# Modulated normalisation, block-masked projection, gated residuals and LoRA SwiGLU feed-forward

A Trainium2 kernel in raw Bass, and a series of changes to it. Each change is traced through the code, then its result is given.

The kernel normalises and modulates the rows of two batches, multiplies them by a block-masked weight, adds a gated residual, and then runs a LoRA-merged feed-forward over 11 hidden tiles. Large products are taken from high and low parts, so `attend` adds three products into each PSUM bank. Each engine has its own instruction stream: the tensor engine transposes and multiplies, the scalar and vector engines normalise, modulate and empty PSUM, and the pool engine computes roots and low parts. The eight PSUM banks (`acc[0]` to `acc[3]`, `up_a`, `up_b` and two `side` banks) are reused for transposes, mask sums, modulation vectors and gates. Counting semaphores alone order the engines, and tables such as `CENTRED`, `NORMS_ACT` and `NORMS_DVE` hold the counts to wait for.

## The inputs

The reference program's inputs, by name, type and shape:

~~~text
L0_attn_data: float32 [2, 512, 512]
L0_attn_mask: int32 [512, 512]
L0_attn_weight: float32 [512, 512]
L0_attn_bias: float32 [512]
L0_ffn_w1: float32 [1376, 512]
L0_ffn_w3: float32 [1376, 512]
L0_ffn_w2: float32 [512, 1376]
L0_ffn_lora_A1: float32 [16, 512]
L0_ffn_lora_B1: float32 [1376, 16]
L0_ffn_lora_A3: float32 [16, 512]
L0_ffn_lora_B3: float32 [1376, 16]
L0_ffn_lora_A2: float32 [16, 1376]
L0_ffn_lora_B2: float32 [512, 16]
L0_c: float32 [2, 512]
L0_wmod: float32 [512, 3072]
~~~

## The kernel

This version passes the check below. Parts that the changes do not touch are left out, as marked.

~~~python
from contextlib import ExitStack
import numpy as np
import concourse.bass as bass
from concourse import mybir
P = 128
ALU = mybir.AluOpType
ACT = mybir.ActivationFunctionType
AX = mybir.AxisListType
F32 = mybir.dt.float32
F32R = mybir.dt.float32r
I32 = mybir.dt.int32
B, S, D, HID, R = 2, 512, 512, 1376, 16
BLOCK = 32
SCALING = 32.0 / 16.0
EPS = 1e-05
GATE_MIN = 0.25
KT = D // P
T = S // P
TILES = B * T
NORMS = 2 * TILES
HT = -(-HID // P)
WIDTH = [min(P, HID - j * P) for j in range(HT)]
NB = D // BLOCK
HALF = D // 2
SLOTS = 4
EARLY_TILES = 2
WARM_MATMULS = 28
RANKS = 4 * R
QUAD = 32
SHIFT_A, SCALE_A, GATE_A, SHIFT_F, SCALE_F, GATE_F = range(6)
# ... lines 31 to 34 left out
LORA_COLS = LORA_A2 + A2_COLS
LORA_FIRST, LORA_EARLY = 2, 4
LORA_CUTS = [(LORA_B13, LORA_B13 + 3 * P), (LORA_A13, LORA_A2), (LORA_A2, LORA_A2 + P), (LORA_B2, LORA_B13),
             (LORA_B13 + 3 * P, LORA_A13), (LORA_A2 + P, LORA_COLS)]
LORA_A = (1, 2, 5)
BLOCK_ONES, KEEP_B, KEEP_A = 0, P, P + 1
HALF_ON = P + 2
KEEP_BIAS = P + 4
IDENT = P + 6
MOD_C = IDENT + P
CONST_COLS = MOD_C + B * KT
PASSES = [(0, 0), (1, 0), (0, 1), (1, 1)]
CHUNKS = 12
LOW_DVE = (8, 9, 10, 11)
WHOLE_DVE = (4, 5, 6, 7, 9, 11)
X1_POOL = (4, 5, 6, 7)
TURN_BANKS = (1, 0, 2, 3)
GATE_COPIES = T
CENTRED = {0: 2, 1: 2, 4: 4, 5: 4, 8: 6, 9: 6, 10: 8}
NORMS_ACT = (2, 4, 7)
NORMS_DVE = (2, 4, 5)
X2_POOL = (0, 1, 2)
STEP_TURN = {3: 0, 4: 1, 5: 2, 6: 3}
MERGES = [("merge", r) for r in range(3 * HT)]
FIRST_MERGES = 2
FILL_H = 2
def side_jobs():
    jobs = [MERGES[2]]
    for s in range(HT):
        jobs += MERGES[3 * (s + 1):3 * (s + 2)]
        if s in STEP_TURN:
            jobs.append(("turn", STEP_TURN[s]))
    return jobs
SIDE_JOBS = side_jobs()
SIDE = {job: n for n, job in enumerate(SIDE_JOBS)}
def build(nc, x, mask, weight, bias, ffn, lora, wmod, consts, out):
# ... lines 71 to 73 left out
    with ExitStack() as ctx:
        def sb(name, shape, dt=F32, at=ctx):
            return at.enter_context(nc.sbuf_tensor(name, shape, dt))
        def sem(name):
            return ctx.enter_context(nc.semaphore(name))
# ... lines 79 to 130 left out
        acc = [ctx.enter_context(nc.psum_tensor(f"acc{t}", [P, D], F32)) for t in range(T)]
        up_a = ctx.enter_context(nc.psum_tensor("up_a", [P, S], F32))
        up_b = ctx.enter_context(nc.psum_tensor("up_b", [P, S], F32))
        side = [ctx.enter_context(nc.psum_tensor(f"side{n}", [P, 512], F32)) for n in range(2)]
# ... lines 135 to 159 left out
        wa_high_ready = sem("wa_high_ready")
        wa_ready = sem("wa_ready")
        mod_out = sem("mod_out")
        mod_rows_ready = sem("mod_rows_ready")
        cols_out = sem("cols_out")
        cols_ready = sem("cols_ready")
        gate_out = sem("gate_out")
        gate_abs_ready = sem("gate_abs_ready")
        gate_sign_ready = sem("gate_sign_ready")
        gates_ready = sem("gates_ready")
        spread_out = sem("spread_out")
        gate_row_ready = sem("gate_row_ready")
        gate_row_loaded = [sem(f"gate_row_loaded{b}") for b in range(B)]
        stats_ready = sem("stats_ready")
        moments_ready = sem("moments_ready")
        exponent_ready = sem("exponent_ready")
        variance_ready = sem("variance_ready")
        rstd_ready = sem("rstd_ready")
        centre_ready = sem("centre_ready")
        normed = sem("normed")
        normed_by_act = sem("normed_by_act")
        turned = sem("turned")
        h_ready = sem("h_ready")
        h_by_dve = sem("h_by_dve")
        high_ready = sem("high_ready")
# ... lines 185 to 210 left out
        def f32(ap):
            return ap.bitcast(F32)
# ... lines 213 to 217 left out
                return src, up_hi[j][:, half], up_lo[j][:, half]
            return raw[0:WIDTH[j], r % SLOTS], down_hi[j][0:WIDTH[j]], down_lo[j][0:WIDTH[j]]
        def lora_place(n):
            lo, hi = LORA_CUTS[n]
            return lora_raw[:, lo:hi]
        front = [up_a, up_b, *side]
        def turn_bank(q):
            i, k = divmod(q, KT)
            return (acc[k], acc[TURN_BANKS[k]], (up_a, up_b, *side)[k])[i]
        def attn_bank(b, t):
            return acc[t] if b else front[t]
        def mask_bank(k):
            return acc[1] if k >= 2 else side[0]
        def mod_out_at(second, f):
            if second:
                return up_a[:, f * P:(f + 1) * P]
            return acc[0][:, 2 * P:3 * P] if f else up_b[:, 0:P]
        def cols_at(second, f):
            if second:
                return up_a[:, HALF + f * P:HALF + (f + 1) * P]
            return acc[0][:, 3 * P:4 * P] if f else up_a[:, 0:P]
        def mods_done(q):
            i, k = divmod(q, KT)
            return 3 if PASSES[i][1] else 1 + k // 2
        def merge_bank(r):
            return side[r] if r < FIRST_MERGES else side[SIDE[("merge", r)] % 2]
        def whole_place(q):
            return {2 * KT - 2: g, 2 * KT - 1: gate_row}[q][:] if q in (2 * KT - 2, 2 * KT - 1) else hbuf[:, q % 2]
        def low_done(q):
            by_dve = sum(n in LOW_DVE for n in range(q + 1))
            return (low_by_dve, by_dve) if q in LOW_DVE else (low_by_pool, q + 1 - by_dve)
        def h_done(q):
            by_dve = sum(n in WHOLE_DVE for n in range(q + 1))
            return (h_by_dve, by_dve) if q in WHOLE_DVE else (h_ready, q + 1 - by_dve)
        def x1_done(n):
            by_pool = sum(m in X1_POOL for m in range(n + 1))
            return (x1_by_pool, by_pool) if n in X1_POOL else (x1_by_dve, n + 1 - by_pool)
        def x2_done(n):
            by_pool = sum(m in X2_POOL for m in range(n + 1))
            return (x2_by_pool, by_pool) if n in X2_POOL else (x2_by_dve, n + 1 - by_pool)
        def gate_rows_out(n):
            return (acc[0][:, P:2 * P], front[1][:, 0:P])[n]
        block = ctx.enter_context(nc.Block())
        @block.sync
        def _(sp):
            def load_x(b):
                for t in range(T):
                    sp.dma_start(xt[:, b, t], x_rows[b, :, t]).then_inc(x_loaded[b][t], 16)
            def load_attention(k):
                sp.dma_start(mask_sb[:, k], mask[:, k]).then_inc(mask_loaded[k], 16)
                sp.dma_start(wa[:, k], weight[:, k]).then_inc(wa_loaded[k], 16)
            def load_lora(n):
                lo, hi = LORA_CUTS[n]
                sp.dma_start(lora_place(n), lora[:, lo:hi]).then_inc(lora_loaded[n], 16)
            def load_mod(lo, hi, loaded):
                sp.dma_start(wmod_sb[:, :, lo * D:hi * D], wmod_rows[:, :, lo * D:hi * D]).then_inc(loaded, 16)
            def load_first_mod(f):
                at = slice(f * D, (f + 1) * D)
                sp.dma_start(wmod_sb[:, :, at], wmod_rows[:, :, at]).then_inc(wmod_a_loaded[f], 16)
            load_x(0)
            sp.dma_start(mask_sb[:, 0], mask[:, 0]).then_inc(mask_loaded[0], 16)
            load_first_mod(0)
            sp.dma_start(wa[:, 0], weight[:, 0]).then_inc(wa_loaded[0], 16)
            load_attention(1)
            load_first_mod(1)
            load_attention(2)
            load_attention(3)
            load_mod(GATE_A, SHIFT_F, wmod_ga_loaded)
            load_x(1)
            for n in range(LORA_FIRST):
                load_lora(n)
            load_mod(SHIFT_F, GATE_F, wmod_f_loaded)
            for r in range(3 * HT):
                if r == 2:
                    load_mod(GATE_F, GATE_F + 1, wmod_gf_loaded)
                    for n in range(LORA_FIRST, len(LORA_CUTS)):
                        load_lora(n)
                if r >= SLOTS:
                    sp.wait_ge(w_ready, r - SLOTS + 1)
                sp.dma_start(raw[:, r % SLOTS], ffn[r]).then_inc(raw_loaded[r % SLOTS], 16)
            sp.wait_ge(gates_ready, 2)
            sp.wait_ge(*low_done(2 * KT - 1))
            sp.wait_ge(*low_done(CHUNKS + T - 1))
# ... lines 301 to 311 left out
        def _(pool):
# ... lines 313 to 315 left out
            nc.gpsimd.memset(f32(ones[:]), 1.0).then_inc(ones_ready, 1)
            def root(n, count):
                pool.wait_ge(moments_ready, n + count)
                at = slice(n, n + count)
                nc.gpsimd.tensor_scalar(rstd[:, at], moments[:, at, 1], EPS, None, ALU.add
                                        ).then_inc(variance_ready, count)
                pool.wait_ge(variance_ready, n + count)
                nc.gpsimd.tensor_tensor(rstd[:, at], rstd[:, at], exponent[:, 0:count], ALU.pow
                                        ).then_inc(rstd_ready, count)
            def low(q):
                i, k = divmod(q, KT)
                b, _ = PASSES[i]
                pool.wait_ge(high_ready, q + 1)
                if q < CHUNKS:
                    pool.wait_ge(*h_done(q))
                    src, tile = whole_place(q), (slice(None), k)
                else:
                    src = work[:, k].rearrange("p (k s) -> p k s", k=KT)
                    tile = (slice(None), slice(None), slice(k * P, (k + 1) * P))
                nc.gpsimd.tensor_tensor(ht_lo[b][tile], src, f32(ht_hi[b][tile]), ALU.subtract
                                        ).then_inc(low_by_pool, 1)
            def spread(j):
                w = WIDTH[j]
                pool.wait_ge(parts_ready, 1 if j < 3 else len(LORA_CUTS))
                pool.wait_ge(half_on_ready, 1)
                if j:
                    pool.wait_ge(merge_out, 3 * (j - 1) + 2)
                for n in range(2):
                    nc.gpsimd.tensor_scalar(b13[:, n, 0:w],
                                            f32(parts[:, LORA_B13 + j * P:LORA_B13 + j * P + w]),
                                            half_on[:, n:n + 1], None, ALU.mult).then_inc(b13_ready, 1)
            def add_x1(n):
                b, t = divmod(n, T)
                pool.wait_ge(attn_gated, n + 1)
                nc.gpsimd.tensor_tensor(xt[:, b, t], mid[n % T], xt[:, b, t], ALU.add).then_inc(x1_by_pool, 1)
            def add_x2(n):
                b, t = divmod(n, T)
                pool.wait_ge(down_gated, n + 1)
                nc.gpsimd.tensor_tensor(xt[:, b, t], raw[:, t], xt[:, b, t], ALU.add).then_inc(x2_by_pool, 1)
            def gate_weight(j):
                w = WIDTH[j]
                dst = gated_sum[j % 2][0:w]
                pool.wait_ge(gate_row_loaded[1], 16 * KT)
                pool.wait_ge(w_ready, 3 * j + 3)
                if j >= 2:
                    pool.wait_ge(gated_low_ready, j - 1)
                nc.gpsimd.tensor_tensor(dst, f32(down_hi[j][0:w]), f32(down_lo[j][0:w]), ALU.add
                                        ).then_inc(down_summed, 1)
                pool.wait_ge(down_summed, j + 1)
                nc.gpsimd.tensor_tensor(dst, dst, gate_row_f[1][0:w], ALU.mult).then_inc(down_weight_gated, 1)
            def gated_low(j):
                w = WIDTH[j]
                pool.wait_ge(gated_high_ready, j + 1)
                nc.gpsimd.tensor_tensor(down_lo[j][0:w], gated_sum[j % 2][0:w], f32(down_hi[j][0:w]), ALU.subtract
                                        ).then_inc(gated_low_ready, 1)
            def masked_weight_low(k):
                pool.wait_ge(wa_high_ready, k + 1)
                nc.gpsimd.tensor_tensor(wa_lo[k][:], wa[:, k], f32(wa_hi[k][:]), ALU.subtract).then_inc(wa_ready, 1)
            pool.wait_ge(ones_ready, 1)
            pool.wait_ge(exponent_ready, 1)
            root(0, 2)
            root(2, 2)
            pool.wait_ge(rstd_ready, 4)
            masked_weight_low(0)
            low(0)
            masked_weight_low(1)
            low(1)
            masked_weight_low(2)
            low(2)
            masked_weight_low(3)
            low(3)
            root(T, 2)
            root(T + 2, 2)
            spread(0)
            low(KT)
            low(KT + 1)
            low(KT + 2)
            low(KT + 3)
            root(2 * T, 2)
            root(2 * T + 2, 2)
            spread(1)
            for n in range(T, TILES):
                add_x1(n)
            spread(2)
            spread(3)
# ... lines 401 to 423 left out
        def _(act):
            act.dma_start(const[:], consts).then_inc(const_loaded, 16)
            act.wait_ge(bias_cleared, 1)
            for q in range(P // QUAD):
                act.dma_start(bias_raw[q * QUAD:q * QUAD + 2], bias).then_inc(bias_loaded, 16)
            act.wait_ge(const_loaded, 16)
            act.wait_ge(silu_c_cleared, 1)
            nc.scalar.activation(silu_c[:, :, 0:B], const[:, MOD_C:MOD_C + B * KT].rearrange("p (k b) -> p k b", b=B),
                                 ACT.Silu).then_inc(silu_c_ready, 1)
            def bias_high():
                act.wait_ge(bias_loaded, 16 * (P // QUAD))
                nc.scalar.activation(bias_parts[:], bias_raw[:], ACT.Copy).then_inc(bias_high_ready, 1)
            def first_mod_evacuate(f):
                act.wait_ge(mod_out, 1 + f)
                nc.scalar.activation(mod_rows[:, 0, f * P:(f + 1) * P], mod_out_at(0, f), ACT.Copy
                                     ).then_inc(mod_rows_ready, 1)
            def mod_evacuate():
                act.wait_ge(mod_out, 3)
                nc.scalar.activation(mod_rows[:, 1], up_a[:, 0:HALF], ACT.Copy).then_inc(mod_rows_ready, 1)
            def norm(n):
                i, t = divmod(n, T)
                act.wait_ge(centre_ready, CENTRED[n])
                if i:
                    act.wait_ge(turned, KT * i)
                nc.scalar.activation(work[:, t], xt[:, PASSES[i][0], t], ACT.Identity, bias=centre[:, n:n + 1],
                                     scale=rstd[:, n:n + 1]).then_inc(normed_by_act, 1)
            def columns_of(q):
                i, k = divmod(q, KT)
                b, second = PASSES[i]
                return shift[:, second, k, b:b + 1], one_plus[:, second, k, b:b + 1]
            def high(q):
                i, k = divmod(q, KT)
                b, second = PASSES[i]
                act.wait_ge(turned, q + 1)
                if second:
                    act.wait_ge(attn_out, T * (b + 1))
                act.wait_ge(cols_ready, mods_done(q))
                bias_col, scale = columns_of(q)
                nc.scalar.activation(ht_hi[b][:, k], turn_bank(q)[:], ACT.Identity, bias=bias_col, scale=scale
                                     ).then_inc(high_ready, 1)
            def whole(q):
                act.wait_ge(high_ready, q + 1)
                if q >= 2:
                    act.wait_ge(*low_done(q - 2))
                bias_col, scale = columns_of(q)
                nc.scalar.activation(whole_place(q), turn_bank(q)[:], ACT.Identity, bias=bias_col, scale=scale
                                     ).then_inc(h_ready, 1)
            def modulate_tile(t):
                b, second = PASSES[3]
                act.wait_ge(turned, CHUNKS + t + 1)
                act.wait_ge(cols_ready, 3)
                src = side[SIDE[("turn", t)] % 2]
                for k in range(KT):
                    last = nc.scalar.activation(
                        work[:, t, k * P:(k + 1) * P], src[:, k * P:(k + 1) * P], ACT.Identity,
                        bias=shift[:, second, k, b:b + 1], scale=one_plus[:, second, k, b:b + 1])
                last.then_inc(h_ready, 1)
                act.wait_ge(*h_done(CHUNKS + t))
                act.wait_ge(attn_out, TILES)
                nc.scalar.activation(ht_hi[b][:, :, t * P:(t + 1) * P], work[:, t].rearrange("p (k s) -> p k s", k=KT),
                                     ACT.Copy).then_inc(high_ready, 1)
            def weight_high(r):
                act.wait_ge(merged, r + 1)
                src, dst, _ = weight_parts(r)
                nc.scalar.activation(dst, src, ACT.Copy).then_inc(w_high_ready, 1)
            def gated_high(j):
                w = WIDTH[j]
                act.wait_ge(h1_out, j + 3)
                act.wait_ge(down_weight_gated, j + 1)
                nc.scalar.activation(down_hi[j][0:w], gated_sum[j % 2][0:w], ACT.Copy).then_inc(gated_high_ready, 1)
            def gate_size(n):
                act.wait_ge(gate_out, n + 1)
                if n:
                    act.wait_ge(gates_ready, 1)
                nc.scalar.activation(gate_abs[:], gate_rows_out(n), ACT.Abs, scale=2.0
                                     ).then_inc(gate_abs_ready, 1)
            def lora_high(n):
                lo, hi = LORA_CUTS[n]
                act.wait_ge(lora_loaded[n], 16)
                nc.scalar.activation(parts[:, lo:hi], lora_place(n), ACT.Copy).then_inc(parts_high_ready, 1)
            def masked_weight_high(k):
                act.wait_ge(wa_masked, k + 1)
                nc.scalar.activation(wa_hi[k][:], wa[:, k], ACT.Copy).then_inc(wa_high_ready, 1)
            bias_high()
            norm(0)
            norm(1)
            first_mod_evacuate(0)
            masked_weight_high(0)
            high(0)
            whole(0)
            masked_weight_high(1)
            high(1)
            whole(1)
            first_mod_evacuate(1)
            masked_weight_high(2)
            high(2)
            whole(2)
            masked_weight_high(3)
            high(3)
            whole(3)
            gate_size(0)
            norm(T)
            norm(T + 1)
            lora_high(0)
            high(4)
            high(5)
            high(6)
            high(7)
            for n in range(1, len(LORA_CUTS)):
                lora_high(n)
            mod_evacuate()
            norm(2 * T)
            norm(2 * T + 1)
            gate_size(1)
            norm(2 * T + 2)
            weight_high(0)
            weight_high(1)
# ... lines 541 to 547 left out
            for s in range(B * HT):
                w = WIDTH[s % HT]
                more = s + 1 < HT
                act.wait_ge(h1_out, s + 1)
                if s:
                    act.wait_ge(g_low_ready, s)
                nc.scalar.activation(g[0:w], up_a[0:w], ACT.Silu).then_inc(silu_ready, 1)
                if more:
                    weight_high(3 * (s + 1))
                    weight_high(3 * (s + 1) + 1)
                if HT <= s < B * HT - 1:
                    gated_high(s - HT)
                act.wait_ge(g_ready, s + 1)
                nc.scalar.activation(g_hi[s % 2][0:w], g[0:w], ACT.Copy).then_inc(g_high_ready, 1)
                if more:
                    weight_high(3 * (s + 1) + 2)
# ... lines 564 to 568 left out
        def _(dve):
            nc.vector.memset(f32(ht_lo[1][:, 0]), 1.0).then_inc(warm_ready, 1)
            def moment(n):
                i, t = divmod(n, T)
                b, second = PASSES[i]
                if second:
                    dve.wait_ge(*x1_done(T * b + t))
                else:
                    dve.wait_ge(x_loaded[b][t], 16)
                if n >= 2:
                    dve.wait_ge(moments_ready, n - 1)
                nc.vector.bn_stats(stats[:, n % 2], xt[:, b, t]).then_inc(stats_ready, 1)
                dve.wait_ge(stats_ready, n + 1)
                nc.vector.bn_aggr(moments[:, n], stats[:, n % 2]).then_inc(moments_ready, 1)
            def norm(n):
                i, t = divmod(n, T)
                b, _ = PASSES[i]
                dve.wait_ge(rstd_ready, n + 1)
                if i:
                    dve.wait_ge(turned, KT * i)
                nc.vector.tensor_scalar(work[:, t], xt[:, b, t], moments[:, n, 0:1], rstd[:, n:n + 1],
                                        ALU.subtract, ALU.mult).then_inc(normed, 1)
            def centres(n):
                dve.wait_ge(rstd_ready, n + 2)
                at = slice(n, n + 2)
                nc.vector.scalar_tensor_tensor(centre[:, at], moments[:, at, 0], -1.0, rstd[:, at],
                                               ALU.mult, ALU.mult).then_inc(centre_ready, 2)
            def low(q):
                i, k = divmod(q, KT)
                b, _ = PASSES[i]
                dve.wait_ge(high_ready, q + 1)
                dve.wait_ge(*h_done(q))
                nc.vector.tensor_tensor(ht_lo[b][:, k], whole_place(q), f32(ht_hi[b][:, k]), ALU.subtract
                                        ).then_inc(low_by_dve, 1)
            def whole(q):
                i, k = divmod(q, KT)
                b, second = PASSES[i]
                dve.wait_ge(high_ready, q + 1)
                dve.wait_ge(cols_ready, mods_done(q))
                if q not in (2 * KT - 2, 2 * KT - 1):
                    dve.wait_ge(*low_done(q - 2))
                nc.vector.tensor_scalar(whole_place(q), turn_bank(q)[:], one_plus[:, second, k, b:b + 1],
                                        shift[:, second, k, b:b + 1], ALU.mult, ALU.add).then_inc(h_by_dve, 1)
            def first_columns(f):
                dve.wait_ge(cols_out, 1 + f)
                src = cols_at(0, f).rearrange("p (v c b) -> p v c b", v=2, c=2)
                ks = slice(2 * f, 2 * f + 2)
                nc.vector.tensor_copy(shift[:, 0, ks], src[:, 0, :, 0:B])
                nc.vector.tensor_scalar(one_plus[:, 0, ks], src[:, 1, :, 0:B], 1.0, None, ALU.add
                                        ).then_inc(cols_ready, 1)
            def columns():
# ... lines 620 to 622 left out
                nc.vector.tensor_scalar(one_plus[:, 1].rearrange("p (f c) b -> p f c b", f=2),
                                        src[:, 1, :, :, 0:B], 1.0, None, ALU.add).then_inc(cols_ready, 1)
            def mask_sum(k):
                dve.wait_ge(mask_loaded[k], 16)
                nc.vector.tensor_reduce(mask_part[:, k * NB:(k + 1) * NB],
                                        mask_sb[:, k].rearrange("p (n c) -> p n c", c=BLOCK),
                                        AX.X, ALU.add).then_inc(mask_summed, 1)
            def mask_on(k):
                blocks = slice(k * NB, (k + 1) * NB)
                dve.wait_ge(mask_out, k + 1)
                nc.vector.tensor_scalar(block_on[:, blocks], mask_bank(k)[:, blocks], 0.0, None, ALU.is_gt
                                        ).then_inc(block_on_ready, 1)
            def mask_weight(k):
                blocks = slice(k * NB, (k + 1) * NB)
                dve.wait_ge(block_on_ready, k + 1)
                dve.wait_ge(wa_loaded[k], 16)
                tile = wa[:, k].rearrange("p (n c) -> p n c", c=BLOCK)
                nc.vector.tensor_tensor(tile, tile, block_on[:, blocks].unsqueeze(2).broadcast_to([P, NB, BLOCK]),
                                        ALU.mult).then_inc(wa_masked, 1)
            def gates_of(n):
                dst = (gates_a, gates_f)[n]
                dve.wait_ge(gate_abs_ready, n + 1)
                nc.vector.tensor_scalar(dst[:], gate_rows_out(n), 0.0, -0.5, ALU.is_ge, ALU.add
                                        ).then_inc(gate_sign_ready, 1)
                dve.wait_ge(gate_sign_ready, n + 1)
                nc.vector.scalar_tensor_tensor(dst[:], gate_abs[:], 2 * GATE_MIN, dst[:], ALU.max, ALU.mult
                                               ).then_inc(gates_ready, 1)
            def gate_copy(q):
                dve.wait_ge(spread_out, 1)
                dve.wait_ge(block_on_ready, KT)
                src = acc[q][:, 2 * P:(2 + B) * P].rearrange("p (b n) -> p b n", b=B)
                nc.vector.tensor_copy(mask_sb[:, 0:B, q * P:(q + 1) * P].bitcast(F32), src
                                     ).then_inc(gate_row_ready, 1)
            def lora_part(n):
                lo, hi = LORA_CUTS[n]
                keep = KEEP_A if n in LORA_A else KEEP_B
                dve.wait_ge(parts_high_ready, n + 1)
                nc.vector.scalar_tensor_tensor(parts[:, lo:hi], f32(parts[:, lo:hi]), const[:, keep:keep + 1],
                                               lora_place(n), ALU.mult, ALU.add).then_inc(parts_ready, 1)
            def bias_part():
                dve.wait_ge(bias_high_ready, 1)
                nc.vector.scalar_tensor_tensor(bias_parts[:], f32(bias_parts[:]), const[:, KEEP_BIAS:KEEP_BIAS + 1],
                                               bias_raw[:], ALU.mult, ALU.add).then_inc(bias_ready, 1)
            def attn_gate(n):
                b, t = divmod(n, T)
                dve.wait_ge(attn_out, n + 1)
                dve.wait_ge(gate_row_ready, GATE_COPIES)
                if b:
                    dve.wait_ge(*x1_done(n - T))
                nc.vector.tensor_tensor(mid[n % T], attn_bank(b, t)[:], gate_row_a[b], ALU.mult).then_inc(attn_gated, 1)
            def add_x1(n):
                b, t = divmod(n, T)
                dve.wait_ge(attn_gated, n + 1)
                nc.vector.tensor_tensor(xt[:, b, t], mid[n % T], xt[:, b, t], ALU.add).then_inc(x1_by_dve, 1)
            def merge(r):
                src, _, _ = weight_parts(r)
                rows = WIDTH[r // 3] if r % 3 == 2 else P
                cols = D if r % 3 == 2 else KT * WIDTH[r // 3]
                dve.wait_ge(raw_loaded[r % SLOTS], 16 * (r // SLOTS + 1))
                dve.wait_ge(merge_out, r + 1)
                w = raw[0:rows, r % SLOTS, 0:cols]
                nc.vector.scalar_tensor_tensor(w, merge_bank(r)[0:rows, 0:cols], SCALING, w,
                                               ALU.mult, ALU.add).then_inc(merged, 1)
            def weight_low(r):
                src, high, low_part = weight_parts(r)
                dve.wait_ge(w_high_ready, r + 1)
                nc.vector.tensor_tensor(low_part, src, f32(high), ALU.subtract).then_inc(w_ready, 1)
            def down_end(n):
                b, t = divmod(n, T)
                dve.wait_ge(down_out, n + 1)
                if b:
                    nc.vector.tensor_tensor(xt[:, b, t], acc[t][:], xt[:, b, t], ALU.add).then_inc(x2_by_dve, 1)
                    return
                dve.wait_ge(gate_row_loaded[b], 16 * KT)
                nc.vector.tensor_tensor(raw[:, t], acc[t][:], gate_row_f[b][:], ALU.mult).then_inc(down_gated, 1)
                if n in X2_POOL:
                    return
# ... lines 700 to 708 left out
            bias_part()
            mask_sum(0)
            norm(2)
            norm(3)
            mask_on(0)
            mask_weight(0)
            first_columns(0)
            mask_sum(1)
            mask_on(1)
            mask_weight(1)
            mask_sum(2)
            mask_on(2)
            mask_weight(2)
            first_columns(1)
            mask_sum(3)
            mask_on(3)
            mask_weight(3)
            moment(4)
            moment(5)
            moment(6)
            moment(7)
            centres(T)
            gates_of(0)
            norm(T + 2)
            norm(T + 3)
            for q in TURN_BANKS:
                gate_copy(q)
            lora_part(0)
            whole(4)
            whole(5)
            whole(6)
            whole(7)
            attn_gate(0)
            attn_gate(1)
            attn_gate(2)
            attn_gate(3)
            add_x1(0)
            add_x1(1)
            add_x1(2)
# ... lines 748 to 766 left out
            low(9)
            attn_gate(T)
            whole(11)
            low(10)
            low(11)
            merge(2)
            attn_gate(T + 1)
            merge(3)
            attn_gate(T + 2)
            merge(4)
            weight_low(2)
            weight_low(3)
            weight_low(4)
            attn_gate(T + 3)
            for s in range(B * HT):
                w = WIDTH[s % HT]
                more = s + 1 < HT
                if 0 < s <= HT - 1:
                    weight_low(3 * (s + 1) - 1)
                if more and s:
                    merge(3 * (s + 1))
                    merge(3 * (s + 1) + 1)
                    weight_low(3 * (s + 1))
                    weight_low(3 * (s + 1) + 1)
                dve.wait_ge(silu_ready, s + 1)
                dve.wait_ge(h3_out, s + 1)
# ... lines 793 to 814 left out
        def _(pe):
            def free_side(job):
                n = SIDE[job]
                if n < 2:
                    pe.wait_ge(*h_done(CHUNKS - 2 + n))
                else:
                    kind, index = SIDE_JOBS[n - 2]
                    if kind == "turn":
                        pe.wait_ge(*h_done(CHUNKS + index))
                    else:
                        pe.wait_ge(merged, index + 1)
                return side[n % 2]
            def turn(q):
                i, k = divmod(q, KT)
                pe.wait_ge(normed_by_act, NORMS_ACT[i])
                pe.wait_ge(normed, NORMS_DVE[i])
                if i == 1:
                    pe.wait_ge(gate_row_ready, k + 1)
                elif i == 2 and k == 0:
                    pe.wait_ge(attn_gated, T)
                    pe.wait_ge(cols_ready, 3)
                elif i == 2 and k == 1:
                    pe.wait_ge(gates_ready, 2)
                elif i == 2:
                    pe.wait_ge(merged, k - 1)
                dst = turn_bank(q)
                for t in range(T):
                    last = nc.tensor.transpose(dst[:, t * P:(t + 1) * P], work[:, t, k * P:(k + 1) * P], ident)
                last.then_inc(turned, 1)
            def turn_tile(t):
                dst = free_side(("turn", t))
                pe.wait_ge(normed, NORMS_DVE[-1] + t + 1)
                for k in range(KT):
                    last = nc.tensor.transpose(dst[:, k * P:(k + 1) * P], work[:, t, k * P:(k + 1) * P], ident)
                last.then_inc(turned, 1)
            def fill(count):
                for _ in range(count):
                    nc.tensor.matmul(side[1][:], ht_lo[1][:, 0, 0:P], ht_lo[1][:, 0], start=True, stop=True)
            def mod_products(second, f):
                if second:
                    pe.wait_ge(wmod_f_loaded, 16)
                    pe.wait_ge(attn_gated, 1)
                else:
                    pe.wait_ge(wmod_a_loaded[f], 16)
                    if f:
                        pe.wait_ge(*h_done(0))
                dst = mod_out_at(second, f)
                for k in range(KT):
                    for q in range(4):
                        at = (SHIFT_F * D if second else 0) + f * D + q * P
                        last = nc.tensor.matmul(dst[q * QUAD:(q + 1) * QUAD], silu_c[:, k],
                                                wmod_sb[:, k, at:at + P], start=(k == 0), stop=(k == KT - 1))
                if f or not second:
                    last.then_inc(mod_out, 1)
            def first_columns(f):
                pe.wait_ge(mod_rows_ready, 1 + f)
                nc.tensor.transpose(cols_at(0, f), mod_rows[:, 0, f * P:(f + 1) * P], ident).then_inc(cols_out, 1)
            def columns():
# ... lines 873 to 875 left out
                last.then_inc(cols_out, 1)
            def gate_rows(n):
                vector = GATE_F if n else GATE_A
                if n:
                    pe.wait_ge(wmod_gf_loaded, 16)
                    pe.wait_ge(attn_gated, 2)
                else:
                    pe.wait_ge(wmod_ga_loaded, 16)
                    pe.wait_ge(block_on_ready, KT)
                for k in range(KT):
                    for q in range(4):
                        at = vector * D + q * P
                        last = nc.tensor.matmul(gate_rows_out(n)[q * QUAD:(q + 1) * QUAD], silu_c[:, k],
                                                wmod_sb[:, k, at:at + P], start=(k == 0), stop=(k == KT - 1))
                last.then_inc(gate_out, 1)
            def gate_spread():
                pe.wait_ge(gates_ready, 1)
                pe.wait_ge(cols_ready, 2)
                pe.wait_ge(h_ready, KT)
                for b in range(B):
                    for q in range(KT):
                        rows = slice(q * QUAD, (q + 1) * QUAD)
                        row = q * QUAD + b
                        last = nc.tensor.matmul(acc[q][:, (2 + b) * P:(3 + b) * P],
                                                ident[rows, row:row + 1].broadcast_to([QUAD, P]), gates_a[rows],
                                                start=True, stop=True)
                last.then_inc(spread_out, 1)
            def mask_blocks(k):
                blocks = slice(k * NB, (k + 1) * NB)
                pe.wait_ge(mask_summed, k + 1)
                if k:
                    pe.wait_ge(block_on_ready, k)
                if k >= 2:
                    pe.wait_ge(*h_done(1))
                nc.tensor.matmul(mask_bank(k)[:, blocks], const[:, BLOCK_ONES:BLOCK_ONES + P], mask_part[:, blocks],
                                 start=True, stop=True).then_inc(mask_out, 1)
            def attend_bias(b, ts=range(T)):
                if b:
                    pe.wait_ge(gate_row_ready, GATE_COPIES)
                for t in ts:
                    if b:
                        pe.wait_ge(*h_done(KT + TURN_BANKS.index(t)))
                    rows = slice(t * QUAD, (t + 1) * QUAD)
                    nc.tensor.matmul(attn_bank(b, t)[:], ones[rows], bias_parts[rows], start=True, stop=False)
            def attend(b, k, m, ts=range(T)):
                if m == 0:
                    pe.wait_ge(high_ready, KT * b + k + 1)
                    if b == 0:
                        pe.wait_ge(wa_high_ready, k + 1)
                elif m == 1:
                    if b == 0:
                        pe.wait_ge(wa_ready, k + 1)
                else:
                    pe.wait_ge(*low_done(KT * b + k))
                h, w = ((ht_hi, wa_hi), (ht_hi, wa_lo), (ht_lo, wa_hi))[m]
                for t in ts:
                    nc.tensor.matmul(attn_bank(b, t)[:], h[b][:, k, t * P:(t + 1) * P], w[k][:], start=False, stop=False)
# ... lines 933 to 945 left out
            def merge(r):
                j, n = divmod(r, 3)
                w = WIDTH[j]
                if r < FIRST_MERGES:
                    pe.wait_ge(attn_gated, T)
                    pe.wait_ge(parts_ready, 2)
                else:
                    free_side(("merge", r))
                dst = merge_bank(r)
                if n < 2:
                    pe.wait_ge(b13_ready, 2 * (j + 1))
                    for k in range(KT // 2):
                        at = LORA_A13 + (n * KT // 2 + k) * P
                        last = nc.tensor.matmul(dst[:, k * 2 * w:(k + 1) * 2 * w], parts[:, at:at + P],
                                                b13[:, :, 0:w], start=True, stop=True)
                else:
                    at, b2 = LORA_A2 + (j // 2) * P, LORA_B2 + j % 2 * D
                    last = nc.tensor.matmul(dst[0:w], parts[:, at:at + w], parts[:, b2:b2 + D], start=True, stop=True)
                last.then_inc(merge_out, 1)
# ... lines 965 to 979 left out
            def down(s, t):
                b, j = divmod(s, HT)
                w = WIDTH[j]
                pe.wait_ge(g_low_ready, s + 1)
                pe.wait_ge(*((gated_low_ready, j + 1) if b else (w_ready, 3 * j + 3)))
                if j == 0:
                    pe.wait_ge(*((down_gated, t + 1) if b else (attn_gated, T + t + 1)))
                hi, lo = (h[s % 2][0:w, t * P:(t + 1) * P] for h in (g_hi, g_lo))
                nc.tensor.matmul(acc[t][:], hi, down_hi[j][0:w], start=(j == 0), stop=False)
# ... lines 989 to 998 left out
            turn(0)
            first_columns(0)
            turn(1)
            turn(2)
            fill(FILL_H)
            mask_blocks(1)
            pe.wait_ge(ones_ready, 1)
            pe.wait_ge(bias_ready, 1)
            pe.wait_ge(cols_ready, 1)
            pe.wait_ge(block_on_ready, 2)
            attend_bias(0)
            attend(0, 0, 0)
            mod_products(0, 1)
            turn(3)
            mask_blocks(2)
            attend(0, 0, 1)
            first_columns(1)
            attend(0, 0, 2)
            mask_blocks(3)
            attend(0, 1, 0)
            attend(0, 1, 1)
            attend(0, 1, 2)
            attend(0, 2, 0)
            gate_rows(0)
            attend(0, 2, 1)
            attend(0, 2, 2)
            gate_spread()
            attend(0, 3, 0)
            turn(4)
            turn(5)
            turn(6)
            turn(7)
            attend_last(0)
            attend_bias(1, TURN_BANKS[:3])
            attend(1, 0, 0, TURN_BANKS[:3])
            attend_bias(1, TURN_BANKS[3:])
            attend(1, 0, 0, TURN_BANKS[3:])
            attend(1, 0, 1)
            attend(1, 0, 2)
            mod_products(1, 0)
# ... lines 1039 to 1056 left out
            for s in range(B * HT):
                more = s + 1 < HT
                if s == HT:
                    pe.wait_ge(high_ready, CHUNKS + T)
                    pe.wait_ge(low_by_pool, CHUNKS + T - len(LOW_DVE))
                pe.wait_ge(*((silu_ready, s) if s else h_done(2 * KT)))
                up(s, 0, up_a, h1_out)
                if more and s != 1:
# ... lines 1065 to 1081 left out
def launch_inputs(x, mask, weight, bias, w1, w3, w2, a1, b1, a3, b3, a2, b2, c, wmod):
    def by_feature(m):
        return m.reshape(KT, P, -1).transpose(1, 0, 2)
# ... lines 1085 to 1089 left out
    def stack(rows):
        return np.tile(rows, (RANKS // R, 1))
# ... lines 1092 to 1114 left out
    return {
# ... lines 1116 to 1118 left out
        "bias": np.tile(bias, (2, 1)),
# ... lines 1120 to 1124 left out
def kernel(L0_attn_data, L0_attn_mask, L0_attn_weight, L0_attn_bias, L0_ffn_w1, L0_ffn_w3, L0_ffn_w2,
# ... lines 1126 to 1134 left out
    for name, a in launch_inputs(*(np.asarray(g) for g in given)).items():
        a = np.ascontiguousarray(a)
        arrays[f"in_{name}"] = a
        args[name] = nc.dram_tensor(f"in_{name}", a.shape, mybir.dt.from_np(a.dtype), kind="ExternalInput").ap()
    out = nc.dram_tensor("out", (B, S, D), F32, kind="ExternalOutput").ap()
# ... lines 1140 to 1142 left out
~~~

## The check

Each version is built for the chip and then run in the instruction-level simulator with its race detector on. The run must end, and the outputs must be finite and agree with the reference within bounds. A version can fail by a data race (a PSUM bank conflict among them), a semaphore race, a deadlock, NaN or inf, wrong values, a read of memory that it has not written, or a refusal by the build. The simulator fills memory that was never written with NaN and refuses most reads of bytes that still belong to an earlier tile.

## Change 1, to the kernel above

~~~diff
--- before.py
+++ after.py
@@ -50,9 +50,9 @@
 X1_POOL = (4, 5, 6, 7)
 TURN_BANKS = (1, 0, 2, 3)
 GATE_COPIES = T
-CENTRED = {0: 2, 1: 2, 4: 4, 5: 4, 8: 6, 9: 6, 10: 8}
-NORMS_ACT = (2, 4, 7)
-NORMS_DVE = (2, 4, 5)
+CENTRED = {0: 2, 1: 2, 4: 4, 5: 4, 6: 6, 8: 8, 9: 8, 10: 10}
+NORMS_ACT = (2, 5, 8)
+NORMS_DVE = (2, 3, 4)
 X2_POOL = (0, 1, 2)
 STEP_TURN = {3: 0, 4: 1, 5: 2, 6: 3}
 MERGES = [("merge", r) for r in range(3 * HT)]
@@ -227,7 +227,7 @@
         def attn_bank(b, t):
             return acc[t] if b else front[t]
         def mask_bank(k):
-            return acc[1] if k >= 2 else side[0]
+            return acc[0] if k >= 2 else side[0]
         def mod_out_at(second, f):
             if second:
                 return up_a[:, f * P:(f + 1) * P]
@@ -382,10 +382,10 @@
             low(1)
             masked_weight_low(2)
             low(2)
+            root(T, 2)
             masked_weight_low(3)
+            root(T + 2, 2)
             low(3)
-            root(T, 2)
-            root(T + 2, 2)
             spread(0)
             low(KT)
             low(KT + 1)
@@ -497,6 +497,12 @@
                     act.wait_ge(gates_ready, 1)
                 nc.scalar.activation(gate_abs[:], gate_rows_out(n), ACT.Abs, scale=2.0
                                      ).then_inc(gate_abs_ready, 1)
+            def gate_copy(q):
+                act.wait_ge(spread_out, 1)
+                act.wait_ge(block_on_ready, KT)
+                src = acc[q][:, 2 * P:(2 + B) * P].rearrange("p (b n) -> p b n", b=B)
+                nc.scalar.activation(mask_sb[:, 0:B, q * P:(q + 1) * P].bitcast(F32), src, ACT.Copy
+                                     ).then_inc(gate_row_ready, 1)
             def lora_high(n):
                 lo, hi = LORA_CUTS[n]
                 act.wait_ge(lora_loaded[n], 16)
@@ -521,9 +527,10 @@
             masked_weight_high(3)
             high(3)
             whole(3)
+            norm(T)
             gate_size(0)
-            norm(T)
             norm(T + 1)
+            norm(T + 2)
             lora_high(0)
             high(4)
             high(5)
@@ -718,18 +725,18 @@
             mask_weight(1)
             mask_sum(2)
             mask_on(2)
+            first_columns(1)
             mask_weight(2)
-            first_columns(1)
             mask_sum(3)
             mask_on(3)
             mask_weight(3)
             moment(4)
             moment(5)
             moment(6)
+            centres(T)
             moment(7)
-            centres(T)
             gates_of(0)
-            norm(T + 2)
+            centres(T + 2)
             norm(T + 3)
             for q in TURN_BANKS:
                 gate_copy(q)
@@ -776,8 +783,8 @@
             merge(4)
             weight_low(2)
             weight_low(3)
+            attn_gate(T + 3)
             weight_low(4)
-            attn_gate(T + 3)
             for s in range(B * HT):
                 w = WIDTH[s % HT]
                 more = s + 1 < HT
@@ -906,7 +913,7 @@
                 if k:
                     pe.wait_ge(block_on_ready, k)
                 if k >= 2:
-                    pe.wait_ge(*h_done(1))
+                    pe.wait_ge(h_ready, 1)
                 nc.tensor.matmul(mask_bank(k)[:, blocks], const[:, BLOCK_ONES:BLOCK_ONES + P], mask_part[:, blocks],
                                  start=True, stop=True).then_inc(mask_out, 1)
             def attend_bias(b, ts=range(T)):
@@ -1008,19 +1015,19 @@
             pe.wait_ge(block_on_ready, 2)
             attend_bias(0)
             attend(0, 0, 0)
+            turn(3)
+            attend(0, 0, 1)
             mod_products(0, 1)
-            turn(3)
+            attend(0, 0, 2)
+            first_columns(1)
             mask_blocks(2)
-            attend(0, 0, 1)
-            first_columns(1)
-            attend(0, 0, 2)
-            mask_blocks(3)
             attend(0, 1, 0)
             attend(0, 1, 1)
+            mask_blocks(3)
             attend(0, 1, 2)
             attend(0, 2, 0)
+            attend(0, 2, 1)
             gate_rows(0)
-            attend(0, 2, 1)
             attend(0, 2, 2)
             gate_spread()
             attend(0, 3, 0)
~~~

This change moves the later mask sums to `acc[0]` behind a shorter wait, gives `norm(T + 2)` to the scalar engine, and reorders work on four engines. Two things are to be checked: whether `CENTRED`, `NORMS_ACT` and `NORMS_DVE` match the increments issued before each wait, and whether every read of `acc[0]` is ordered against the writes of `mask_blocks`, `mod_products(0, 1)` and `first_columns(1)`.

On the scalar engine two norms precede pass 1, which now has `norm(T)`, `norm(T + 1)` and `norm(T + 2)`, and pass 2 adds three more. `normed_by_act` therefore reaches 2, 5 and 8, as `NORMS_ACT` says. The vector engine loses one norm, so its 4 and 5 become 3 and 4. The added `centres(T + 2)` raises `centre_ready` to 6 for `norm(6)` and puts the pass-2 counts 2 higher, as `CENTRED` has them. It needs `rstd_ready` at 8, from `root(T + 2, 2)` after `moment(7)`, and `gate_size(0)` stands ahead of `norm(T + 2)`. The counts match and no wait closes a circle.

`mod_products(0, 1)` waits for `h_ready` at 1, after `high(0)` and `whole(0)` have read `acc[0]`. The next write, `first_columns(1)`, waits for `mod_rows_ready` at 2, posted by `first_mod_evacuate(1)`, and `mask_blocks(2)` follows it. `mask_on(2)` awaits `mask_out` at 3, so the column copies, which stand behind it on the vector engine, read after `mask_blocks(2)` has written. Both precede `mask_sum(3)`, whose `mask_summed` at 4 `mask_blocks(3)` awaits. `mask_on(3)` posts the fourth `block_on_ready`, for which `gate_rows(0)` waits. Every read is fenced.

Verdict: it passes the check.

Result: the version passed the check.

## Change 2, to the kernel above

~~~diff
--- before.py
+++ after.py
@@ -227,7 +227,7 @@
         def attn_bank(b, t):
             return acc[t] if b else front[t]
         def mask_bank(k):
-            return acc[1] if k >= 2 else side[0]
+            return acc[0] if k >= 2 else side[0]
         def mod_out_at(second, f):
             if second:
                 return up_a[:, f * P:(f + 1) * P]
@@ -906,7 +906,7 @@
                 if k:
                     pe.wait_ge(block_on_ready, k)
                 if k >= 2:
-                    pe.wait_ge(*h_done(1))
+                    pe.wait_ge(h_ready, 1)
                 nc.tensor.matmul(mask_bank(k)[:, blocks], const[:, BLOCK_ONES:BLOCK_ONES + P], mask_part[:, blocks],
                                  start=True, stop=True).then_inc(mask_out, 1)
             def attend_bias(b, ts=range(T)):
~~~

This change places the mask sums for `k >= 2` in `acc[0]` instead of `acc[1]` and makes `mask_blocks` wait for `h_ready` at 1. Two things are to be checked: whether that count covers the reads of `acc[0]` by `high(0)` and `whole(0)`, and whether the reads by `first_mod_evacuate(1)` and `mask_on(2)` are ordered against tensor-engine writes to that bank.

`high(0)` and `whole(0)` read `acc[0]`, which is `turn_bank(0)`. `whole(0)` stands after `high(0)` on the scalar engine and posts the first `h_ready`, so a count of 1 covers both reads.

`mod_products(0, 1)` fills `acc[0][:, 2 * P:3 * P]` and brings `mod_out` to 2; `turn(3)` and `mask_blocks(2)` follow it. `first_mod_evacuate(1)` waits only for that 2, which says nothing about later matmuls, and it stands behind `whole(1)`. `mask_blocks(2)` waits for `mask_summed` at 3, `block_on_ready` at 2 and `h_ready` at 1, none posted by the evacuation. The matmul can thus write columns 32 to 47 while the scalar engine reads columns 256 to 383. The Trainium skill's page "PSUM — Partial Sum Buffer" counts this as a collision although the columns are disjoint.

A second fault lies at `mask_on(2)`: `first_columns(1)` writes the bank with no wait for the third `block_on_ready`. It is met later, because `first_columns(1)` needs `mod_rows_ready` at 2 from the evacuation that already races.

Verdict: it fails with a data race.

Result: the version failed with a data race.

~~~text
PsumBankConflict: PSUM bank conflict (core 0): Activation READ(acc0) and the earlier PE WRITE(acc0) both use PSUM bank 0, partitions 0-31, and nothing orders them: the earlier instruction is PE instruction #90 and engine Activation is only synchronized with PE instructions through #85. Two engines may not access one 2048-byte PSUM bank within the same 32-partition quadrant at the same time, reads included and whether or not their bytes overlap (here partitions 0-127 on PE and 0-127 on Activation): the bank is one single-ported RAM per partition and the hardware does not arbitrate. On trn2 the NEFF runs to completion and NRT reports TRAINIUM_NC_ERROR_TYPE_PSUM_COLLISION (NRT_EXEC_COMPLETED_WITH_ERR, code 1004), a colliding read can return corrupted data and a colliding Activation or DVE write is mostly dropped; measured for every pairing of a PE write, an Activation read or write and a DVE read or write in one block, clean across quadrants and across banks. Order the two with a semaphore wait, or put them on different banks. (neuron-cc's scheduler fences such pairs, in a pass concourse does not run; Tile serializes the accesses to each PSUM bank.)
[cut]
~~~

## Change 3, to the kernel above

~~~diff
--- before.py
+++ after.py
@@ -227,7 +227,7 @@
         def attn_bank(b, t):
             return acc[t] if b else front[t]
         def mask_bank(k):
-            return acc[1] if k >= 2 else side[0]
+            return acc[0] if k >= 2 else side[0]
         def mod_out_at(second, f):
             if second:
                 return up_a[:, f * P:(f + 1) * P]
~~~

This change places the mask sums for `k >= 2` in `acc[0]` instead of `acc[1]` and leaves every wait and the instruction order as they were. Two things are to be checked: whether `mask_blocks(2)` writes `acc[0]` only when `first_mod_evacuate(1)` is not reading that bank, and whether `first_columns(1)` writes it only when `mask_on(2)` is not reading it.

`h_done(1)` is (`h_ready`, 2), and `whole(1)` posts that second count. On the scalar engine the next instruction after `whole(1)` is `first_mod_evacuate(1)`, which reads `acc[0][:, 2 * P:3 * P]` and waits for `mod_out` at 2. The tensor engine posts that with `mod_products(0, 1)`, ahead of `turn(3)` and `mask_blocks(2)`. The evacuation announces its end through `mod_rows_ready` at 2, and the tensor engine first waits for that in `first_columns(1)`, which stands after `mask_blocks(2)`.

So the count of 2 ends one instruction short. Once `whole(1)` is done, the evacuation reads `acc[0]` while the mask matmul is free to write columns 32 to 47 of the same bank on all partitions. By the Trainium skill's page "PSUM — Partial Sum Buffer", such a pair collides whether or not its bytes overlap.

The second place is open too: `first_columns(1)` waits for no `block_on_ready` from `mask_on(2)`. That conflict comes later, since `first_columns(1)` follows `mask_blocks(2)` and needs the evacuation finished.

Verdict: it fails with a data race.

Result: the version failed with a data race.

~~~text
PsumBankConflict: PSUM bank conflict (core 0): PE WRITE(acc0) and the earlier Activation READ(acc0) both use PSUM bank 0, partitions 0-31, and nothing orders them: the earlier instruction is Activation instruction #17 and engine PE is only synchronized with Activation instructions through #16. Two engines may not access one 2048-byte PSUM bank within the same 32-partition quadrant at the same time, reads included and whether or not their bytes overlap (here partitions 0-127 on Activation and 0-127 on PE): the bank is one single-ported RAM per partition and the hardware does not arbitrate. On trn2 the NEFF runs to completion and NRT reports TRAINIUM_NC_ERROR_TYPE_PSUM_COLLISION (NRT_EXEC_COMPLETED_WITH_ERR, code 1004), a colliding read can return corrupted data and a colliding Activation or DVE write is mostly dropped; measured for every pairing of a PE write, an Activation read or write and a DVE read or write in one block, clean across quadrants and across banks. Order the two with a semaphore wait, or put them on different banks. (neuron-cc's scheduler fences such pairs, in a pass concourse does not run; Tile serializes the accesses to each PSUM bank.)
[cut]
~~~

## Change 4, on top of change 1

~~~diff
--- before.py
+++ after.py
@@ -282,8 +282,8 @@
             load_first_mod(1)
             load_attention(2)
             load_attention(3)
+            load_x(1)
             load_mod(GATE_A, SHIFT_F, wmod_ga_loaded)
-            load_x(1)
             for n in range(LORA_FIRST):
                 load_lora(n)
             load_mod(SHIFT_F, GATE_F, wmod_f_loaded)
@@ -528,10 +528,12 @@
             high(3)
             whole(3)
             norm(T)
+            norm(T + 1)
             gate_size(0)
-            norm(T + 1)
             norm(T + 2)
             lora_high(0)
+            for q in TURN_BANKS:
+                gate_copy(q)
             high(4)
             high(5)
             high(6)
@@ -654,12 +656,6 @@
                 dve.wait_ge(gate_sign_ready, n + 1)
                 nc.vector.scalar_tensor_tensor(dst[:], gate_abs[:], 2 * GATE_MIN, dst[:], ALU.max, ALU.mult
                                                ).then_inc(gates_ready, 1)
-            def gate_copy(q):
-                dve.wait_ge(spread_out, 1)
-                dve.wait_ge(block_on_ready, KT)
-                src = acc[q][:, 2 * P:(2 + B) * P].rearrange("p (b n) -> p b n", b=B)
-                nc.vector.tensor_copy(mask_sb[:, 0:B, q * P:(q + 1) * P].bitcast(F32), src
-                                     ).then_inc(gate_row_ready, 1)
             def lora_part(n):
                 lo, hi = LORA_CUTS[n]
                 keep = KEEP_A if n in LORA_A else KEEP_B
@@ -738,8 +734,6 @@
             gates_of(0)
             centres(T + 2)
             norm(T + 3)
-            for q in TURN_BANKS:
-                gate_copy(q)
             lora_part(0)
             whole(4)
             whole(5)
@@ -1027,10 +1021,10 @@
             attend(0, 1, 2)
             attend(0, 2, 0)
             attend(0, 2, 1)
+            attend(0, 2, 2)
             gate_rows(0)
-            attend(0, 2, 2)
+            attend(0, 3, 0)
             gate_spread()
-            attend(0, 3, 0)
             turn(4)
             turn(5)
             turn(6)
~~~

This change moves all four `gate_copy` calls from the vector engine to the scalar engine, issues `load_x(1)` earlier, and reorders `gate_size(0)`, `gate_rows(0)` and `gate_spread`. Two things are to be checked: whether the waits linking `gate_size(0)`, `gates_of(0)`, `norm(T + 2)`, `gate_spread` and `gate_copy` form no cycle, and whether each `gate_row_ready` count guarantees that the bank `turn` overwrites has been copied.

`gate_size(0)` needs `gate_out` at 1 from `gate_rows(0)`, which waits for `wmod_ga_loaded` and four `block_on_ready`, and follows `attend(0, 2, 2)`, whose last need is `low(2)`. The norms now ahead of it need `centres(T)`, fed by `root(T, 2)`, which comes right after `low(2)` on the pool engine. `gates_of(0)` follows `gate_size(0)`, `centres(T + 2)` follows `gates_of(0)`, and `norm(T + 2)` follows that. `gate_spread` needs `gates_ready` at 1, `cols_ready` at 2 and `h_ready` at 4, all posted without `norm(T + 2)` or a copy. `gate_copy` comes last, so there is no cycle.

The scalar engine copies banks 1, 0, 2, 3. Its queue is strict FIFO by the Trainium skill's page "PSUM — Partial Sum Buffer", so counts 1 to 4 name these banks in order. `turn(4)` to `turn(7)` wait for `k + 1` and write `acc[TURN_BANKS[k]]`, the same four. `attn_gate` and `attend_bias(1)` wait for all 4, and the `block_on_ready` wait keeps the copies behind every `mask_sum` read of `mask_sb`.

Verdict: it passes the check.

Result: the version passed the check.

## Change 5, to the kernel above

~~~diff
--- before.py
+++ after.py
@@ -49,7 +49,7 @@
 WHOLE_DVE = (4, 5, 6, 7, 9, 11)
 X1_POOL = (4, 5, 6, 7)
 TURN_BANKS = (1, 0, 2, 3)
-GATE_COPIES = T
+GATE_COPIES = T // 2
 CENTRED = {0: 2, 1: 2, 4: 4, 5: 4, 8: 6, 9: 6, 10: 8}
 NORMS_ACT = (2, 4, 7)
 NORMS_DVE = (2, 4, 5)
@@ -169,6 +169,7 @@
         gates_ready = sem("gates_ready")
         spread_out = sem("spread_out")
         gate_row_ready = sem("gate_row_ready")
+        gate_row_by_act = sem("gate_row_by_act")
         gate_row_loaded = [sem(f"gate_row_loaded{b}") for b in range(B)]
         stats_ready = sem("stats_ready")
         moments_ready = sem("moments_ready")
@@ -282,8 +283,8 @@
             load_first_mod(1)
             load_attention(2)
             load_attention(3)
+            load_x(1)
             load_mod(GATE_A, SHIFT_F, wmod_ga_loaded)
-            load_x(1)
             for n in range(LORA_FIRST):
                 load_lora(n)
             load_mod(SHIFT_F, GATE_F, wmod_f_loaded)
@@ -382,10 +383,11 @@
             low(1)
             masked_weight_low(2)
             low(2)
+            root(T, 2)
+            low(3)
+            root(T + 2, 2)
+            pool.wait_ge(gates_ready, 1)
             masked_weight_low(3)
-            low(3)
-            root(T, 2)
-            root(T + 2, 2)
             spread(0)
             low(KT)
             low(KT + 1)
@@ -497,6 +499,12 @@
                     act.wait_ge(gates_ready, 1)
                 nc.scalar.activation(gate_abs[:], gate_rows_out(n), ACT.Abs, scale=2.0
                                      ).then_inc(gate_abs_ready, 1)
+            def gate_copy(q):
+                act.wait_ge(spread_out, 1)
+                act.wait_ge(block_on_ready, KT)
+                src = acc[q][:, 2 * P:(2 + B) * P].rearrange("p (b n) -> p b n", b=B)
+                nc.scalar.activation(mask_sb[:, 0:B, q * P:(q + 1) * P].bitcast(F32), src, ACT.Copy
+                                     ).then_inc(gate_row_by_act, 1)
             def lora_high(n):
                 lo, hi = LORA_CUTS[n]
                 act.wait_ge(lora_loaded[n], 16)
@@ -521,10 +529,12 @@
             masked_weight_high(3)
             high(3)
             whole(3)
-            gate_size(0)
             norm(T)
             norm(T + 1)
+            gate_size(0)
             lora_high(0)
+            for q in TURN_BANKS[0::2]:
+                gate_copy(q)
             high(4)
             high(5)
             high(6)
@@ -667,6 +677,7 @@
                 b, t = divmod(n, T)
                 dve.wait_ge(attn_out, n + 1)
                 dve.wait_ge(gate_row_ready, GATE_COPIES)
+                dve.wait_ge(gate_row_by_act, GATE_COPIES)
                 if b:
                     dve.wait_ge(*x1_done(n - T))
                 nc.vector.tensor_tensor(mid[n % T], attn_bank(b, t)[:], gate_row_a[b], ALU.mult).then_inc(attn_gated, 1)
@@ -728,10 +739,10 @@
             moment(6)
             moment(7)
             centres(T)
-            gates_of(0)
             norm(T + 2)
             norm(T + 3)
-            for q in TURN_BANKS:
+            gates_of(0)
+            for q in TURN_BANKS[1::2]:
                 gate_copy(q)
             lora_part(0)
             whole(4)
@@ -829,7 +840,7 @@
                 pe.wait_ge(normed_by_act, NORMS_ACT[i])
                 pe.wait_ge(normed, NORMS_DVE[i])
                 if i == 1:
-                    pe.wait_ge(gate_row_ready, k + 1)
+                    pe.wait_ge(gate_row_ready if k % 2 else gate_row_by_act, k // 2 + 1)
                 elif i == 2 and k == 0:
                     pe.wait_ge(attn_gated, T)
                     pe.wait_ge(cols_ready, 3)
@@ -912,6 +923,7 @@
             def attend_bias(b, ts=range(T)):
                 if b:
                     pe.wait_ge(gate_row_ready, GATE_COPIES)
+                    pe.wait_ge(gate_row_by_act, GATE_COPIES)
                 for t in ts:
                     if b:
                         pe.wait_ge(*h_done(KT + TURN_BANKS.index(t)))
@@ -1019,11 +1031,11 @@
             attend(0, 1, 1)
             attend(0, 1, 2)
             attend(0, 2, 0)
-            gate_rows(0)
             attend(0, 2, 1)
             attend(0, 2, 2)
+            gate_rows(0)
+            attend(0, 3, 0)
             gate_spread()
-            attend(0, 3, 0)
             turn(4)
             turn(5)
             turn(6)
~~~

This change splits the gate copies between the scalar and vector engines with a second semaphore, and reorders loads, roots, gates and attention products. Two things are to be checked: whether each wait on `gate_row_by_act` or `gate_row_ready` covers the copy of the bank or `mask_sb` columns used next, and whether the `gates_ready` wait before `masked_weight_low(3)` can be met without anything that follows it.

`TURN_BANKS[0::2]` is (1, 2), copied by the scalar engine and counted in `gate_row_by_act`; `TURN_BANKS[1::2]` is (0, 3), copied by the vector engine and counted in `gate_row_ready`. `turn(4)` writes `acc[1]` after `gate_row_by_act` at 1, `turn(5)` writes `acc[0]` after `gate_row_ready` at 1, and `turn(6)` and `turn(7)` write `acc[2]` and `acc[3]` after the respective counts of 2. `attn_gate` and `attend_bias(1)` wait for 2 on both, hence all four column ranges of `mask_sb`. The two copying engines share no bank, and their destination columns are disjoint.

Before its `gates_ready` wait the pool engine has issued `masked_weight_low(2)`, `low(3)` and `root(T + 2, 2)`, so `wa_ready` reaches 3 and `rstd_ready` reaches 8. That lets the vector engine pass `centres(T)`, `norm(T + 2)` and `norm(T + 3)` to `gates_of(0)`. The scalar norms ahead of `gate_size(0)` need `centre_ready` at 4 and `turned` at 4. `gate_rows(0)` stands behind `attend(0, 2, 1)` and `attend(0, 2, 2)`, which need `wa_ready` at 3 and `low(2)`. Nothing here needs the fourth `wa_ready`, so the wait is met.

Verdict: it passes the check.

Result: the version passed the check.
